# A change to a kernel

A Trainium2 kernel in Tile for eight cores. Each change is traced through the code before it is run; then its result is given, and at the end why.

## The inputs

From the reference program:

~~~python
kernel_name = 'mk_recurrent_d1_jaxref_r4_78e0d2'
~~~

The reference program's inputs, by name, type and shape, before any split over the cores:

~~~text
L0_attn_x: bfloat16 [8, 512, 512]
L0_attn_Wq: bfloat16 [512, 512]
L0_attn_Wk: bfloat16 [512, 512]
L0_attn_Wv: bfloat16 [512, 512]
L0_attn_Wo: bfloat16 [512, 512]
L0_attn_Wg1: bfloat16 [512, 32]
L0_attn_Wg2: bfloat16 [32, 512]
L0_attn_norm_weight: bfloat16 [512]
L0_ffn_gate_w: bfloat16 [16, 512]
L0_ffn_Wg: bfloat16 [16, 512, 128]
L0_ffn_Wu: bfloat16 [16, 512, 128]
L0_ffn_Wd: bfloat16 [16, 128, 512]
L0_ffn_sWg: bfloat16 [512, 128]
L0_ffn_sWu: bfloat16 [512, 128]
L0_ffn_sWd: bfloat16 [128, 512]
L0_ffn_shared_gate_w: bfloat16 [512, 1]
~~~

## The kernel

This version passes the check below. Lines that stand in the diff are not repeated here, as marked.

~~~python
from contextlib import ExitStack
import numpy as np
import ml_dtypes
import concourse.bass as bass
import concourse.tile as tile
from concourse import mybir
from concourse.libnrt import PhysicalAddress, logical_to_physical_core_id
from concourse.replica_groups import get_dma_mask_from_physical
BF = mybir.dt.bfloat16
F32 = mybir.dt.float32
ACT = mybir.ActivationFunctionType
ALU = mybir.AluOpType
D = 512
T = 512
H = 16
HD = 32
C = 128
# ... lines 18 to 23 stand in the diff
    bf = ml_dtypes.bfloat16
    slope = 2.0 ** (-8.0 * (np.arange(H) + 1.0) / H)
    half = HD // 2
    theta = 10000.0 ** (-2.0 * np.arange(half) / HD)
    ang = np.arange(T)[:, None] * theta[None, :]
    cos, sin = np.cos(ang), np.sin(ang)
    cos32 = np.concatenate([cos, cos], 1)
    sin32 = np.concatenate([-sin, sin], 1)
    p = np.arange(128)
    i = np.arange(C, dtype=np.float64)
    tab = {}
    tab["ident"] = np.eye(128)
    tab["ones"] = np.ones((128, 128))
# ... lines 37 to 42 stand in the diff
    tab["decq"] = np.stack([decq[4 * j + p // 32] for j in range(4)], 1).reshape(128, 4 * C)
    tab["deck"] = np.exp(-slope[None] * (C - 1.0 - i[:, None]))
    tab["mask"] = (p[:, None] // 32 == p[None] // 32).astype(np.float64)
    lam = np.exp(-slope * C)
    tab["lam"] = np.stack([lam[4 * j + p // 32] for j in range(4)], 1)
    diff = i[None, :] - i[:, None]
# ... lines 49 to 55 stand in the diff
            at += tab[k].shape[1]
        packs.append((np.concatenate([tab[k] for k in names], 1).astype(np.float32).astype(bf), off))
    return packs
def _rsqrt(nc, eng, pool, out, v, shape, steps):
# ... lines 60 to 73 stand in the diff
    x = ins["L0_attn_x"]
    packs = _tables()
    with ExitStack() as ctx:
        wp = ctx.enter_context(tc.tile_pool(name="wp", bufs=1))
        act = ctx.enter_context(tc.tile_pool(name="act", bufs=1))
        tmp = ctx.enter_context(tc.tile_pool(name="tmp", bufs=2))
        psA = ctx.enter_context(tc.tile_pool(name="psA", bufs=4, space=bass.MemoryType.PSUM))
        psM = ctx.enter_context(tc.tile_pool(name="psM", bufs=2, space=bass.MemoryType.PSUM))
        psC = ctx.enter_context(tc.tile_pool(name="psC", bufs=2, space=bass.MemoryType.PSUM))
        def bankA(shape, dt=F32):
            return psA.tile(shape, dt, name="A")
        def bankM(shape, dt=F32):
            return psM.tile(shape, dt, name="M")
        def bankC(shape, dt=F32):
            return psC.tile(shape, dt, name="C")
        xs = act.tile([128, NT, D], BF, name="xs")
        xv = x[0].rearrange("(c p) d -> p c d", p=128)
        const = {}
        def load_pack(i, eng):
            arr, off = packs[i]
            t = wp.tile(list(arr.shape), BF, name=f"pack{i}")
            eng.dma_start(out=t[:], in_=nc.inline_tensor(arr, name=f"ctab{i}")[:, :])
            for k, (a, n) in off.items():
                const[k] = t[:, a : a + n]
        def load_w(name, n):
# ... lines 99 to 110 stand in the diff
        nc.scalar.dma_start(out=gw16[:], in_=ins["L0_ffn_gate_w"][:, :])
        nc.sync.dma_start(out=xs[:, 2, :], in_=xv[:, 2, :])
# ... lines 113 to 147 stand in the diff
        rstd = act.tile([128, NT], F32, name="rstd")
        nmean = act.tile([128, NT], F32, name="nmean")
        xn = [tmp.tile([128, D], BF, name="xn", bufs=4) for _ in range(NT)]
        xT = act.tile([128, 4, T], BF, name="xT")
        xnT = act.tile([128, 4, T], BF, name="xnT")
        st = {}
        def stats(t):
            st[t] = tmp.tile([128, 6], F32, name="st", bufs=4)
            nc.vector.bn_stats(st[t][:], xs[:, t, :])
        def spread(ts):
            us = slice(ts[0], ts[-1] + 1)
            for t in ts:
                nc.vector.bn_aggr(mv[:, t, :], st[t][:])
            nc.scalar.activation(sd[:, us], mv[:, us, 1], ACT.Sqrt, bias=eps[:])
        def norm(ts):
            us = slice(ts[0], ts[-1] + 1)
            nc.vector.reciprocal(rstd[:, us], sd[:, us])
            for t in ts:
# ... lines 166 to 171 stand in the diff
            for c in range(4):
                nc.tensor.transpose(px[:, c, :], sv[:, c, :], ident)
            nc.scalar.copy(dst, px[:])
        kr = act.tile([128, NT, D], BF, name="kr")
        qr = {}
        qkT = act.tile([128, 2, 4, T], BF, name="qkT")
        qd = act.tile([128, 4, T], BF, name="qd")
        vs = act.tile([128, NT, D], BF, name="vs")
        vd = act.tile([128, 3, D], BF, name="vd")
        g1 = act.tile([HD, T], BF, name="g1")
        th = act.tile([128, NT, D], BF, name="th")
        qk = {}
        def proj(t, w):
            pp = bankA([128, D])
            for c in range(4):
                nc.tensor.matmul(pp[:], xnT[:, c, tsl[t]], w[:, c, :], start=c == 0, stop=c == 3)
            return pp
        def gate(t):
            pg = bankM([128, D])
            nc.tensor.matmul(pg[:], g1[:, tsl[t]], wg2[:], start=True, stop=True)
            nc.scalar.activation(th[:, t, :], pg[:], ACT.Tanh, scale=0.5)
        def proj_qk(t, a):
            if a == 0:
                qk[t] = tmp.tile([128, 2, D], BF, name="qks")
            nc.scalar.activation(qk[t][:, a, :], proj(t, (wq, wk)[a])[:], ACT.Silu)
        def rot(t):
            s = qk[t]
            t1 = s[:].rearrange("p q (h d) -> p (q h) d", d=HD)
            t2 = tmp.tile([128, 2 * H, 2, 16], BF, name="t2")
            sv = s[:].rearrange("p q (h a d) -> p (q h) a d", a=2, d=16)
            cosb = const["cos"][:, t * HD : (t + 1) * HD].unsqueeze(1).to_broadcast([128, 2 * H, HD])
            sk = const["sin"][:, t * HD : (t + 1) * HD].rearrange("p (a d) -> p a d", a=2)
            for a in range(2):
                nc.vector.tensor_mul(
                    t2[:, :, a, :], sv[:, :, 1 - a, :], sk[:, a, :].unsqueeze(1).to_broadcast([128, 2 * H, 16])
                )
            nc.vector.tensor_mul(t1, t1, cosb)
            qr[t] = tmp.tile([128, D], BF, name="qr")
            for a, dst in ((0, qr[t][:]), (1, kr[:, t, :])):
                hh = slice(a * H, a * H + H)
                nc.vector.tensor_add(
                    dst,
                    t1[:, hh].rearrange("p h d -> p (h d)"),
                    t2[:, hh].rearrange("p h a d -> p (h a d)"),
                )
        def qk_T(t):
            pT = bankC([128, 2, 4, 128], BF)
            for a in range(2):
                for j in range(4):
# ... lines 221 to 233 stand in the diff
                )
        gwT = act.tile([128, 4, E + 1], BF, name="gwT")
        csum = act.tile([128, E + 1], F32, name="csum")
# ... lines 237 to 249 stand in the diff
            transpose_x(xn[t][:], xnT[:, :, tsl[t]], bankC)
        def logits():
            pl = bankC([128, NT, 32])
            for t in range(NT):
                for c in range(4):
                    nc.tensor.matmul(pl[:, t, : E + 1], xT[:, c, tsl[t]], gwT[:, c, :], start=c == 0, stop=c == 3)
            for t in range(NT):
# ... lines 257 to 263 stand in the diff
                nc.vector.max_index(i8[:, t, :], m8[:, t, :], L[:, t, :E])
        ctx.enter_context(
            tc.manual_schedule(
                engines={mybir.EngineType.PE, mybir.EngineType.Activation, mybir.EngineType.DVE}
            )
        )
        nc.scalar.activation(sd[:, 0:1], eps[:], ACT.Sqrt)
        raw_T(0)
        stats(0)
        spread([0])
        stats(1)
        norm([0])
        raw_T(1)
        norm_T(0)
        pt = bankC([128, 4, E], BF)
        gv = gw16[:].rearrange("e (p c) -> e c p", c=4)
        for c in range(4):
            nc.tensor.transpose(pt[:, c, :], gv[:, c, :], ident[:E, :E])
        stats(2)
        stats(3)
        spread([1, 2, 3])
# ... lines 285 to 408 stand in the diff
            pT = bankC([128, 4, 128], BF)
            for b in range(4):
                nc.tensor.transpose(pT[:, b, :], hs[t][:, b].rearrange("p k g -> p (k g)"), ident)
            hT[t] = tmp.tile([128, 4, 128], BF, name="hT")
            nc.scalar.copy(hT[t][:], pT[:])
        def flip_shared(t):
            pT = bankC([128, 128], BF)
            nc.tensor.transpose(pT[:], hsh[t][:], ident)
            hshT[t] = tmp.tile([128, 128], BF, name="hshT")
            nc.scalar.copy(hshT[t][:], pT[:])
        def down(t):
            def go():
                parts = 2 if t == NT - 1 else 1
                n = D // parts
                for i in range(parts):
                    cols = slice(i * n, (i + 1) * n)
                    acc = bankC([128, n])
                    for b in range(4):
                        nc.tensor.matmul_sparse(
                            acc[:], hT[t][:, b, :], tagd[:, t, :], ed[:, :, b, cols], start=b == 0, stop=False
                        )
                    nc.tensor.matmul(acc[:], hshT[t][:], swd[:, cols], start=False, stop=True)
                    gs[t, i] = tmp.tile([128, n], BF, name="gs")
                    nc.scalar.activation(gs[t, i][:], acc[:], ACT.Silu)
# ... lines 433 to 457 stand in the diff
                    units.pop(0)()
        S = act.tile([128, 3, 4, 128], BF, name="S")
        dT = const["dT"].rearrange("p (h j t) -> p h j t", h=4, j=4)
        maskb = const["mask"].unsqueeze(1).to_broadcast([128, 4, 128])
        lamb = const["lam"].unsqueeze(2).to_broadcast([128, 4, 128])
        def state(c):
            pS = bankC([128, 4, 128])
            for j in range(4):
                js = slice(j * 128, (j + 1) * 128)
                nc.tensor.matmul(pS[:, j, :], kr[:, c, js], vd[:, c, js], start=True, stop=True)
# ... lines 468 to 480 stand in the diff
                    hp = slice(32 * h, 32 * h + 32)
                    nc.tensor.matmul(
                        psc[h][:, j, :], qkT[hp, 1, j, tsl[c]], qkT[hp, 0, j, tsl[c]], start=True, stop=True
                    )
            sc[c] = tmp.tile([128, 4, 4, C], BF, name="sc")
# ... lines 486 to 494 stand in the diff
                if c > 0:
                    nc.tensor.matmul(
                        po[:, j * 128 : (j + 1) * 128],
                        qd[:, j, tsl[c]],
                        S[:, c - 1, j, :],
                        start=True,
                        stop=True,
                        skip_group_check=True,
                    )
                for h in range(4):
                    hs_ = slice((4 * j + h) * HD, (4 * j + h + 1) * HD)
                    nc.tensor.matmul(
# ... lines 507 to 525 stand in the diff
            for j in range(4):
                nc.tensor.transpose(pT[:, j, :], ov[:, j * 128 : (j + 1) * 128], ident)
            oT[c] = tmp.tile([128, 4, 128], BF, name="oT")
            nc.scalar.copy(oT[c][:], pT[:])
        def wout(c):
            pw = bankC([128, D])
            for j in range(4):
                nc.tensor.matmul(pw[:], oT[c][:, j, :], wo[:, j, :], start=j == 0, stop=j == 3)
            nc.scalar.copy(th[:, c, :], pw[:])
            done.add(("att", c))
            if ("moe", c, 0) in done:
                final(c, 0, slice(0, D))
        ov = out.rearrange("b (c p) d -> p b c d", p=128)
        with tc.collective(replica_groups=[list(range(8))], shared_outs=[recv[:]], sems=NT + 1) as cc:
            sent = []
            def final(t, i, cols):
                if ("moe", t, i) not in done or ("att", t) not in done:
                    return
                g, n = gs[t, i], len(sent)
                nc.vector.tensor_mul(g[:], g[:], th[:, t, cols])
                nc.vector.tensor_add(xs[:, t, cols], g[:], xs[:, t, cols])
                for arm in tc.SwitchCoreId([mybir.EngineType.Pool], n=128):
                    rank = arm.logical % 8
                    dst = logical_to_physical_core_id(arm.logical - rank, arm.node_id_4, trn_type="TRN2")
                    pa = PhysicalAddress.from_phys(dst)
                    mask = get_dma_mask_from_physical(arm.pa.phys, dst)
                    if rank:
                        cc.remote_dma(
                            recv[:, rank - 1, t, cols],
                            xs[:, t, cols],
                            remote_sem=cc.sems[n],
                            pid=pa.pnc,
                            routing_id=pa.rid,
                            dma_engine_mask=mask,
                        )
                    else:
                        if not sent:
                            cc.wait_entry_barrier(synchronizes=[recv[:, 0, 0, :]])
                        cc.wait_inc(cc.sems[n], 3 * 16 + 4 * 8, acquire=[recv[:, :, t, cols]])
                sent.append(t)
                for arm in tc.SwitchCoreId([mybir.EngineType.SP], n=128):
# ... lines 567 to 591 stand in the diff
~~~

## The check

Each version is built for the chip and then run in the instruction-level simulator with its race detector on. The run must end, and the outputs must be finite and agree with the reference within bounds. A version can fail by a data race, a semaphore race, a deadlock, NaN or inf, wrong values, a read of memory that it has not written, or a refusal by the build. The simulator fills memory that was never written with NaN and refuses most reads of bytes that still belong to an earlier tile. Tile gives a tile its slot at its first write; tiles of one tag take their slots in the order in which the code first writes them, while other ready work may be reordered; a deadlock over slots is found when the kernel is built.

## Change 1, to the kernel above

~~~diff
--- before.py
+++ after.py
@@ -18,6 +18,7 @@
 NT = 4
 E = 16
 F = 128
+SL = 11
 def input_shard_spec():
     return {"L0_attn_x": (("core_a", "core_b", "hbm"), None, None)}
 def _tables():
@@ -37,6 +38,11 @@
     nib = np.zeros((128, 32))
     nib[p, (127 - p) // 4] = 16.0 ** ((127 - p) % 4)
     tab["nib"] = nib
+    tab["utri"] = (p[:, None] < p[None]).astype(np.float64)
+    tab["iota"] = np.tile(np.arange(128.0), (128, 1))
+    tab["thr"] = np.tile(128.0 * np.arange(8), (128, 1))
+    tab["tri"] = np.tile((np.arange(4)[None] < np.arange(4)[:, None]).astype(np.float64).reshape(1, 16), (128, 1))
+    tab["tok"] = p[:, None] + 128.0 * (np.arange(16)[None] // 4 % 2)
     tab["cos"] = cos32.reshape(NT, C, HD).transpose(1, 0, 2).reshape(C, NT * HD)
     tab["sin"] = sin32.reshape(NT, C, HD).transpose(1, 0, 2).reshape(C, NT * HD)
     decq = np.exp(-slope[:, None] * (i[None] + 1.0))
@@ -49,7 +55,7 @@
     dt = np.where(diff[None] >= 0, np.exp(-slope[:, None, None] * np.maximum(diff, 0)[None]), 0.0)
     tab["dT"] = dt.reshape(4, 4, C, C).transpose(2, 1, 0, 3).reshape(C, H * C)
     packs = []
-    for names in (["ident", "ones", "nib"], ["cos", "sin", "decq", "deck", "mask", "lam"], ["dT"]):
+    for names in (["ident"], ["ones", "nib", "utri", "iota", "thr", "tri", "tok"], ["cos", "sin", "decq", "deck", "mask", "lam"], ["dT"]):
         off, at = {}, 0
         for k in names:
             off[k] = (at, tab[k].shape[1])
@@ -60,14 +66,12 @@
     I32 = mybir.dt.int32
     y = pool.tile(shape, F32, name="rsy")
     a = pool.tile(shape, F32, name="rsa")
-    nc.vector.tensor_scalar(y[:].bitcast(I32), v.bitcast(I32), 1, None, ALU.arith_shift_right)
-    nc.vector.tensor_scalar(y[:].bitcast(I32), y[:].bitcast(I32), -1, 0x5F3759DF, ALU.mult, ALU.add)
+    yield eng.tensor_scalar(y[:].bitcast(I32), v.bitcast(I32), 1, None, ALU.arith_shift_right)
+    yield eng.tensor_scalar(y[:].bitcast(I32), y[:].bitcast(I32), -1, 0x5F3759DF, ALU.mult, ALU.add)
     for k in range(steps):
-        o = out if k == steps - 1 else y[:]
-        eng.tensor_mul(a[:], y[:], y[:])
-        eng.tensor_mul(a[:], a[:], v)
-        eng.tensor_scalar(a[:], a[:], -0.5, 1.5, ALU.mult, ALU.add)
-        eng.tensor_mul(o, a[:], y[:])
+        yield eng.tensor_mul(a[:], y[:], y[:])
+        yield eng.scalar_tensor_tensor(a[:], a[:], -0.5, v, ALU.mult, ALU.mult)
+        yield eng.scalar_tensor_tensor(out if k == steps - 1 else y[:], a[:], 1.5, y[:], ALU.add, ALU.mult)
 def kernel(tc, ins, outs):
     nc = tc.nc
     out = outs[0]
@@ -99,12 +103,15 @@
             t = wp.tile([128, 4, n], BF, name=name)
             nc.sync.dma_start(out=t[:], in_=ins[name][:, :].rearrange("(p c) n -> p c n", c=4))
             return t
-        xq = act.tile([128, 4, 4, T], BF, name="xq")
         eps = act.tile([128, 1], F32, name="eps")
         sd = act.tile([128, NT], F32, name="sd")
+        ex = act.tile([128, NT, 5, 4], BF, name="ex")
         nc.vector.memset(eps[:], 1e-5)
+        nc.gpsimd.memset(ex[:], 0.0)
         gw16 = wp.tile([E, D], BF, name="gw16")
         sgw = wp.tile([128, 4], BF, name="sgw")
+        qtag = wp.tile([128, 1], F32, name="qtag")
+        qtag_np = (17476.0 * (np.arange(128) // 32)).astype(np.float32).reshape(128, 1)
         nc.sync.dma_start(out=xs[:, 0, :], in_=xv[:, 0, :])
         load_pack(0, nc.scalar)
         nc.sync.dma_start(out=xs[:, 1, :], in_=xv[:, 1, :])
@@ -113,35 +120,38 @@
         nc.scalar.dma_start(out=xs[:, 3, :], in_=xv[:, 3, :])
         wq = load_w("L0_attn_Wq", D)
         nc.gpsimd.dma_start(out=sgw[:], in_=ins["L0_ffn_shared_gate_w"].rearrange("(p c) o -> p (c o)", c=4))
-        nc.gpsimd.memset(xq[:], 0.0)
+        load_pack(1, nc.scalar)
+        nc.gpsimd.dma_start(out=qtag[:], in_=nc.inline_tensor(qtag_np, name="qtagc")[:, :])
         wk = load_w("L0_attn_Wk", D)
-        load_pack(1, nc.sync)
         wv = load_w("L0_attn_Wv", D)
+        load_pack(2, nc.sync)
         wg1 = load_w("L0_attn_Wg1", HD)
         wg2 = wp.tile([HD, D], BF, name="wg2")
         nc.sync.dma_start(out=wg2[:], in_=ins["L0_attn_Wg2"][:, :])
-        eg = wp.tile([128, 4, 4, 4, F], BF, name="eg")
-        eu = wp.tile([128, 4, 4, 4, F], BF, name="eu")
-        ed = wp.tile([128, 4, 4, D], BF, name="ed")
-        def load_e(dst, name):
-            for j in range(4):
-                src = ins[name][4 * j : 4 * j + 4].rearrange("r (q g c) f -> g r q (c f)", q=4, c=4)
-                nc.sync.dma_start(out=dst[32 * j : 32 * j + 32].rearrange("g r q c f -> g r q (c f)"), in_=src)
-        load_e(eg, "L0_ffn_Wg")
-        load_pack(2, nc.sync)
+        eg = wp.tile([128, E, 4, F], BF, name="eg")
+        eu = wp.tile([128, E, 4, F], BF, name="eu")
+        for e in range(0, E, 2):
+            for dst, name in ((eg, "L0_ffn_Wg"), (eu, "L0_ffn_Wu")):
+                nc.sync.dma_start(
+                    out=dst[:, e : e + 2].rearrange("p e c f -> p e (c f)"),
+                    in_=ins[name][e : e + 2].rearrange("e (p c) f -> p e (c f)", c=4),
+                )
+        load_pack(3, nc.sync)
+        nw = wp.tile([128, 4], BF, name="nw")
+        nc.sync.dma_start(out=nw[:], in_=ins["L0_attn_norm_weight"].rearrange("(j p) -> p j", p=128))
         wo = wp.tile([128, 4, D], BF, name="wo")
         nc.sync.dma_start(out=wo[:], in_=ins["L0_attn_Wo"][:, :].rearrange("(j p) n -> p j n", p=128))
-        nw = wp.tile([128, 4], BF, name="nw")
-        nc.sync.dma_start(out=nw[:], in_=ins["L0_attn_norm_weight"].rearrange("(j p) -> p j", p=128))
-        load_e(eu, "L0_ffn_Wu")
         sw = wp.tile([128, 4, 2, F], BF, name="sw")
         nc.sync.dma_start(out=sw[:, :, 0], in_=ins["L0_ffn_sWg"].rearrange("(p c) n -> p c n", c=4))
         nc.sync.dma_start(out=sw[:, :, 1], in_=ins["L0_ffn_sWu"].rearrange("(p c) n -> p c n", c=4))
         swd = wp.tile([F, D], BF, name="swd")
         nc.sync.dma_start(out=swd[:], in_=ins["L0_ffn_sWd"][:, :])
+        ed = wp.tile([128, 4, 4, D], BF, name="ed")
         for j in range(4):
             src = ins["L0_ffn_Wd"][4 * j : 4 * j + 4].rearrange("r (b g) d -> g r b d", g=32)
             nc.sync.dma_start(out=ed[32 * j : 32 * j + 32], in_=src)
+        xrow = [nc.dram_tensor(f"xrow{h}", [256, D], BF) for h in range(2)]
+        hrow = [nc.dram_tensor(f"hrow{h}", [SL * 128, F], BF) for h in range(2)]
         ident = const["ident"]
         tsl = [slice(t * 128, (t + 1) * 128) for t in range(NT)]
         mv = act.tile([128, NT, 2], F32, name="mv")
@@ -166,6 +176,7 @@
                 nc.vector.tensor_scalar(
                     xn[t][:], xs[:, t, :], mv[:, t, 0:1], rstd[:, t : t + 1], ALU.subtract, ALU.mult
                 )
+                nc.gpsimd.dma_start(out=xrow[t // 2][t % 2 * 128 : t % 2 * 128 + 128, :], in_=xn[t][:])
         def transpose_x(src, dst, bank):
             px = bank([128, 4, 128], BF)
             sv = src.rearrange("t (p c) -> t c p", c=4)
@@ -221,13 +232,13 @@
                     nc.tensor.transpose(pT[:, a, j, :], (qr[t][:], kr[:, t, :])[a][:, j * 128 : (j + 1) * 128], ident)
             nc.scalar.copy(qkT[:, :, :, tsl[t]], pT[:])
             if t > 0:
-                nc.gpsimd.tensor_mul(
+                nc.vector.tensor_mul(
                     qd[:, :, tsl[t]], qkT[:, 0, :, tsl[t]], const["decq"].rearrange("p (j t) -> p j t", j=4)
                 )
         def proj_v(t):
             nc.scalar.copy(vs[:, t, :], proj(t, wv)[:])
             if t < 3:
-                nc.gpsimd.tensor_mul(
+                nc.vector.tensor_mul(
                     vd[:, t, :].rearrange("p (h d) -> p h d", d=HD),
                     vs[:, t, :].rearrange("p (h d) -> p h d", d=HD),
                     const["deck"].unsqueeze(2).to_broadcast([128, H, HD]),
@@ -237,13 +248,173 @@
         L = act.tile([128, NT, E + 1], F32, name="L")
         m8 = act.tile([128, NT, 8], F32, name="m8")
         i8 = act.tile([128, NT, 8], mybir.dt.uint32, name="i8")
+        I32, U16 = mybir.dt.int32, mybir.dt.uint16
+        AX = mybir.AxisListType.X
         dv = act.tile([128, NT, 4], F32, name="dv")
         sm = act.tile([128, NT], F32, name="sm")
         cw = act.tile([128, NT, 5], F32, name="cw")
-        ef = act.tile([128, NT, 4], BF, name="ef")
-        R = act.tile([128, NT * 4, 32], BF, name="R")
-        tagk = act.tile([128, NT, 4, 32], mybir.dt.uint16, name="tagk")
-        tagd = act.tile([128, NT, 32], mybir.dt.uint16, name="tagd")
+        ef = act.tile([128, NT, 4], F32, name="ef")
+        gf = act.tile([128, NT, 4], F32, name="gf")
+        e4 = act.tile([128, NT, 4], F32, name="e4")
+        oh = act.tile([128, NT, 4, 4], BF, name="oh")
+        big = act.tile([128, 2, 4, 8], F32, name="big")
+        tgl = act.tile([128, 2, 4], F32, name="tgl")
+        prod = act.tile([128, 2, 4, 4], F32, name="prod")
+        bs = act.tile([128, 2, 4], F32, name="bs")
+        posg = act.tile([128, NT, 4], F32, name="posg")
+        sl = act.tile([128, NT, 4, 4], F32, name="sl")
+        slot = act.tile([128, NT, 4], I32, name="slot")
+        tli = act.tile([128, 16], I32, name="tli")
+        psi = act.tile([128, 16], I32, name="psi")
+        tlf = act.tile([128, 16], F32, name="tlf")
+        psf = act.tile([128, 16], F32, name="psf")
+        oht = act.tile([128, 16, SL], BF, name="oht")
+        info = act.tile([128, 16, 2, SL], BF, name="info")
+        ohp = xT[:].rearrange("p c (a m) -> p (c a) m", m=128)
+        gidx = act.tile([128, 2, SL], I32, name="gidx")
+        e4s = act.tile([128, 2, SL], BF, name="e4s")
+        R = act.tile([128, 2 * SL, 32], BF, name="R")
+        Rd = act.tile([128, 16, 32], BF, name="Rd")
+        ge = act.tile([1, 2, SL, 3], F32, name="ge")
+        gr = act.tile([1, 2, SL], F32, name="gr")
+        goff = act.tile([1, 2, SL], I32, name="goff")
+        tags = act.tile([128, 2 * SL, 32], U16, name="tags")
+        tagd = act.tile([128, NT, 32], U16, name="tagd")
+        xg = {}
+        def select():
+            nc.vector.tensor_copy(ef[:], i8[:, :, :4])
+            nc.vector.tensor_scalar(gf[:], ef[:], 4.0, None, ALU.is_ge)
+            nc.vector.scalar_tensor_tensor(gf[:], ef[:], 8.0, gf[:], ALU.is_ge, ALU.add)
+            nc.vector.scalar_tensor_tensor(gf[:], ef[:], 12.0, gf[:], ALU.is_ge, ALU.add)
+            nc.vector.tensor_tensor(
+                oh[:],
+                gf[:].unsqueeze(3).to_broadcast([128, NT, 4, 4]),
+                const["iota"][:, :4].unsqueeze(1).unsqueeze(1).to_broadcast([128, NT, 4, 4]),
+                ALU.is_equal,
+            )
+            for k in range(4):
+                nc.vector.tensor_add(ex[:, :, k + 1, :], ex[:, :, k, :], oh[:, :, k, :])
+            pcnt = bankC([128, 24])
+            for t in range(NT):
+                o = pcnt[:, 4 * t : 4 * t + 4]
+                nc.tensor.matmul(o, const["utri"], ex[:, t, 4, :], start=True, stop=t % 2 == 0)
+                if t % 2:
+                    nc.tensor.matmul(o, const["ones"], ex[:, t - 1, 4, :], start=False, stop=True)
+            for h in range(2):
+                for u in range(2):
+                    nc.tensor.matmul(
+                        pcnt[:, 16 + 4 * h : 20 + 4 * h], const["ones"], ex[:, 2 * h + u, 4, :], start=u == 0, stop=u == 1
+                    )
+            nc.vector.tensor_tensor(
+                big[:].rearrange("p h g m -> p (h g) m"),
+                pcnt[:, 16:24].unsqueeze(2).to_broadcast([128, 8, 8]),
+                const["thr"].unsqueeze(1).to_broadcast([128, 8, 8]),
+                ALU.is_gt,
+            )
+            nc.vector.tensor_reduce(tgl[:], big[:], AX, ALU.add)
+            nc.vector.tensor_mul(
+                prod[:],
+                tgl[:].unsqueeze(2).to_broadcast([128, 2, 4, 4]),
+                const["tri"].rearrange("p (g h) -> p g h", g=4).unsqueeze(1).to_broadcast([128, 2, 4, 4]),
+            )
+            nc.vector.tensor_reduce(bs[:], prod[:], AX, ALU.add)
+            for h in range(2):
+                nc.vector.scalar_tensor_tensor(
+                    posg[:, 2 * h : 2 * h + 2, :],
+                    bs[:, h, :].unsqueeze(1).to_broadcast([128, 2, 4]),
+                    128.0,
+                    pcnt[:, 8 * h : 8 * h + 8].rearrange("p (u g) -> p u g", u=2),
+                    ALU.mult,
+                    ALU.add,
+                )
+            nc.vector.tensor_add(sl[:], ex[:, :, :4, :], posg[:].unsqueeze(2).to_broadcast([128, NT, 4, 4]))
+            nc.vector.tensor_mul(sl[:], sl[:], oh[:])
+            with nc.allow_low_precision("slot numbers are small integers"):
+                nc.vector.tensor_reduce(slot[:], sl[:], AX, ALU.add)
+            sf = slot[:].rearrange("p t k -> p (t k)")
+            nc.vector.tensor_scalar(psi[:], sf, 127, None, ALU.bitwise_and)
+            nc.vector.tensor_scalar(tli[:], sf, 7, None, ALU.arith_shift_right)
+            nc.vector.tensor_copy(psf[:], psi[:])
+            nc.vector.tensor_copy(tlf[:], tli[:])
+            nc.vector.scalar_tensor_tensor(e4[:], gf[:], -4.0, ef[:], ALU.mult, ALU.add)
+        def invert():
+            nc.vector.tensor_tensor(
+                oht[:],
+                tlf[:].unsqueeze(2).to_broadcast([128, 16, SL]),
+                const["iota"][:, :SL].unsqueeze(1).to_broadcast([128, 16, SL]),
+                ALU.is_equal,
+            )
+            for b, w in ((0, const["tok"]), (1, e4[:].rearrange("p t k -> p (t k)"))):
+                nc.vector.tensor_mul(info[:, :, b, :], oht[:], w.unsqueeze(2).to_broadcast([128, 16, SL]))
+            pinv = bankC([128, 2, 2, SL])
+            for a in range(16):
+                nc.vector.tensor_scalar(ohp[:, a, :], const["iota"], psf[:, a : a + 1], None, ALU.is_equal)
+                nc.tensor.matmul(pinv[:, a // 8], ohp[:, a, :], info[:, a], start=a % 8 == 0, stop=a % 8 == 7)
+                if a % 8 == 7:
+                    h = a // 8
+                    nc.vector.tensor_copy(gidx[:, h, :], pinv[:, h, 0, :])
+                    nc.vector.tensor_copy(e4s[:, h, :], pinv[:, h, 1, :])
+                    for i in range(SL):
+                        n = h * SL + i
+                        xg[n] = tmp.tile([128, D], BF, name="xgr", bufs=10)
+                        nc.gpsimd.indirect_dma_start(
+                            out=xg[n][:],
+                            out_offset=None,
+                            in_=xrow[h][:, :],
+                            in_offset=bass.IndirectOffsetOnAxis(ap=gidx[:, h, i : i + 1], axis=0),
+                        )
+        def tag_rows():
+            nc.vector.tensor_mul(
+                R[:],
+                const["nib"].unsqueeze(1).to_broadcast([128, 2 * SL, 32]),
+                e4s[:].rearrange("p h i -> p (h i)").unsqueeze(2).to_broadcast([128, 2 * SL, 32]),
+            )
+            nc.vector.tensor_mul(
+                Rd[:],
+                const["nib"].unsqueeze(1).to_broadcast([128, 16, 32]),
+                ef[:].rearrange("p t k -> p (t k)").unsqueeze(2).to_broadcast([128, 16, 32]),
+            )
+            nc.vector.tensor_tensor(
+                ge[:],
+                const["iota"][0:1, :SL].unsqueeze(1).unsqueeze(3).to_broadcast([1, 2, SL, 3]),
+                bs[0:1, :, 1:4].unsqueeze(2).to_broadcast([1, 2, SL, 3]),
+                ALU.is_ge,
+            )
+            nc.vector.tensor_reduce(gr[:], ge[:], AX, ALU.add)
+            nc.vector.tensor_scalar(goff[:], gr[:], 4.0, None, ALU.mult)
+        def tag_cols():
+            for h in range(2):
+                hs_ = slice(h * SL, h * SL + SL)
+                pt = bankC([128, SL, 32])
+                nc.tensor.matmul(
+                    pt[:].rearrange("p a i -> p (a i)"),
+                    const["ones"],
+                    R[:, hs_].rearrange("p a i -> p (a i)"),
+                    start=True,
+                    stop=True,
+                )
+                nc.vector.tensor_scalar(tags[:, hs_], pt[:], qtag[:], None, ALU.add)
+            pr = bankC([128, NT, 4, 32])
+            nc.tensor.matmul(
+                pr[:].rearrange("p t k i -> p (t k i)"),
+                const["ones"],
+                Rd[:].rearrange("p a i -> p (a i)"),
+                start=True,
+                stop=True,
+            )
+            for k in range(4):
+                kp = slice(32 * k, 32 * k + 32)
+                nc.vector.tensor_copy(tagd[kp], pr[kp, :, k, :])
+        def weights():
+            nc.vector.tensor_sub(dv[:], m8[:, :, :4], m8[:, :, 0:1].to_broadcast([128, NT, 4]))
+            nc.vector.tensor_mul(dv[:], dv[:], rstd[:].unsqueeze(2).to_broadcast([128, NT, 4]))
+            nc.vector.tensor_mul(cw[:, :, 4], L[:, :, E], rstd[:])
+            nc.scalar.activation(dv[:], dv[:], ACT.Exp)
+            nc.scalar.activation(cw[:, :, 4], cw[:, :, 4], ACT.Tanh, scale=0.5)
+            nc.vector.tensor_scalar(cw[:, :, 4], cw[:, :, 4], 0.5, 0.5, ALU.mult, ALU.add)
+            nc.vector.tensor_reduce(sm[:], dv[:], AX, ALU.add)
+            nc.vector.reciprocal(sm[:], sm[:])
+            nc.vector.tensor_mul(cw[:, :, :4], dv[:], sm[:].unsqueeze(2).to_broadcast([128, NT, 4]))
         def raw_T(t):
             transpose_x(xs[:, t, :], xT[:, :, tsl[t]], bankA)
         def norm_T(t):
@@ -257,7 +428,6 @@
                 nc.vector.scalar_tensor_tensor(
                     L[:, t, :], csum[:], nmean[:, t : t + 1], pl[:, t, : E + 1], ALU.mult, ALU.add
                 )
-            nc.vector.tensor_mul(L[:], L[:], rstd[:].unsqueeze(2).to_broadcast([128, NT, E + 1]))
             for t in range(NT):
                 nc.vector.max(m8[:, t, :], L[:, t, :E])
             for t in range(NT):
@@ -285,124 +455,115 @@
         raw_T(2)
         raw_T(3)
         norm([1, 2, 3])
+        nc.vector.tensor_scalar(nmean[:], mv[:, :, 0], -1.0, None, ALU.mult)
         proj_qk(0, 0)
         norm_T(1)
-        proj_qk(0, 1)
-        norm_T(2)
         nc.vector.tensor_copy(gwT[:, :, :E], pt[:])
         nc.vector.tensor_copy(gwT[:, :, E : E + 1], sgw[:].unsqueeze(2))
         pc = bankC([128, E + 1])
         for c in range(4):
             nc.tensor.matmul(pc[:], const["ones"], gwT[:, c, :], start=c == 0, stop=c == 3)
         nc.vector.tensor_copy(csum[:], pc[:])
-        nc.vector.tensor_scalar(nmean[:], mv[:, :, 0], -1.0, None, ALU.mult)
+        proj_qk(0, 1)
+        logits()
+        norm_T(2)
         proj_qk(1, 0)
         proj_qk(1, 1)
+        norm_T(3)
+        proj_qk(2, 0)
+        select()
+        proj_qk(2, 1)
+        proj_v(0)
+        proj_v(1)
+        invert()
         rot(0)
-        norm_T(3)
-        for q in range(4):
-            qp = slice(32 * q, 32 * q + 32)
-            nc.gpsimd.tensor_copy(xq[qp, q, :, :], xnT[qp, :, :])
-        proj_qk(2, 0)
-        proj_qk(2, 1)
+        proj_qk(3, 0)
+        proj_qk(3, 1)
+        tag_rows()
         rot(1)
         qk_T(0)
-        proj_qk(3, 0)
-        proj_qk(3, 1)
-        logits()
-        rot(2)
-        qk_T(1)
-        rot(3)
         pg1 = bankM([HD, T])
         for c in range(4):
             nc.tensor.matmul(pg1[:], wg1[:, c, :], xnT[:, c, :], start=c == 0, stop=c == 3)
         nc.scalar.copy(g1[:], pg1[:])
-        proj_v(0)
-        nc.vector.tensor_copy(ef[:], i8[:, :, :4])
-        nc.vector.tensor_mul(
-            R[:],
-            const["nib"].unsqueeze(1).to_broadcast([128, NT * 4, 32]),
-            ef[:].rearrange("p t k -> p (t k)").unsqueeze(2).to_broadcast([128, NT * 4, 32]),
-        )
-        qk_T(2)
-        proj_v(1)
+        proj_v(2)
+        tag_cols()
+        rot(2)
+        qk_T(1)
         gate(0)
         gate(1)
-        proj_v(2)
-        qk_T(3)
-        pr = bankC([128, NT, 4, 32])
-        nc.tensor.matmul(
-            pr[:].rearrange("p t k i -> p (t k i)"),
-            const["ones"],
-            R[:].rearrange("p a i -> p (a i)"),
-            start=True,
-            stop=True,
-        )
-        nc.vector.tensor_copy(tagk[:], pr[:])
-        for k in range(4):
-            kp = slice(32 * k, 32 * k + 32)
-            nc.vector.tensor_copy(tagd[kp], tagk[kp, :, k, :])
-        nc.vector.tensor_sub(dv[:], m8[:, :, :4], m8[:, :, 0:1].to_broadcast([128, NT, 4]))
         proj_v(3)
+        rot(3)
+        qk_T(2)
         gate(2)
         gate(3)
+        qk_T(3)
+        weights()
         nwf = act.tile([128, 4], F32, name="nwf")
         nc.vector.tensor_copy(nwf[:], nw[:])
         for j in range(4):
-            nc.vector.tensor_scalar(wo[:, j, :], wo[:, j, :], nwf[:, j : j + 1], None, ALU.mult)
-        nc.scalar.activation(dv[:], dv[:], ACT.Exp)
-        nc.scalar.activation(cw[:, :, 4], L[:, :, E], ACT.Tanh, scale=0.5)
-        nc.vector.tensor_scalar(cw[:, :, 4], cw[:, :, 4], 0.5, 0.5, ALU.mult, ALU.add)
-        nc.vector.tensor_reduce(sm[:], dv[:], mybir.AxisListType.X, ALU.add)
-        nc.vector.reciprocal(sm[:], sm[:])
-        nc.vector.tensor_mul(cw[:, :, :4], dv[:], sm[:].unsqueeze(2).to_broadcast([128, NT, 4]))
+            nc.scalar.mul(wo[:, j, :], wo[:, j, :], nwf[:, j : j + 1])
         recv = act.tile([128, 7, NT, D], BF, name="recv")
         hs = {}
-        hsh = {}
-        units = []
+        hsh, hg, xgT = {}, {}, {}
+        gs, hT, hshT = {}, {}, {}
         done = set()
-        live = {}
-        gs, hT, hshT = {}, {}, {}
-        def half(t, k, w):
-            def go():
-                if w == 0 and k == 0:
-                    hs[t] = tmp.tile([128, 4, 4, 32], BF, name="hs")
-                lone = t == NT - 1 and k > 1 and w == 1
-                if k % 2 == 0 or lone:
-                    live[w] = bankM([128, 2, F])
-                pm, n = live[w], 0
-                src, k0 = (eg, eu)[w], k - k % 2
-                for q in range(4):
-                    for c in range(4):
-                        nc.tensor.matmul_sparse(
-                            pm[:, k % 2, :],
-                            xq[:, q, c, tsl[t]],
-                            tagk[:, t, k, :],
-                            src[:, :, q, c, :],
-                            start=n == 0,
-                            stop=n == 15,
+        goffs = nc.values_load_multi_w_load_instructions(
+            goff[:].rearrange("p h i -> p (h i)"), engines=(mybir.EngineType.PE,), min_val=0, max_val=E - 4
+        )[1]
+        def slot_T(i):
+            px = bankC([128, 4, 128], BF)
+            sv = xg[i][:].rearrange("t (p c) -> t c p", c=4)
+            for c in range(4):
+                nc.tensor.transpose(px[:, c, :], sv[:, c, :], ident)
+            xgT[i] = tmp.tile([128, 4, 128], BF, name="xgT")
+            (nc.scalar.copy, nc.vector.tensor_copy)[i % 2](xgT[i][:], px[:])
+        def slot_unit(i):
+            h, l = divmod(i, SL)
+            if i == 0:
+                slot_T(0)
+            if i + 1 < 2 * SL:
+                slot_T(i + 1)
+            pm = bankM([128, 2, F])
+            for w, src in enumerate((eg, eu)):
+                for c in range(4):
+                    nc.tensor.matmul_sparse(
+                        pm[:, w, :],
+                        xgT[i][:, c, :],
+                        tags[:, i, :],
+                        src[:, bass.ds(goffs[i], 4), c, :],
+                        start=c == 0,
+                        stop=c == 3,
+                    )
+            sg = tmp.tile([128, F], BF, name="sg")
+            nc.scalar.activation(sg[:], pm[:, 0, :], ACT.Silu)
+            hr = tmp.tile([128, F], BF, name="hr", bufs=3)
+            nc.vector.tensor_mul(hr[:], pm[:, 1, :], sg[:])
+            nc.sync.dma_start(out=hrow[h][l * 128 : (l + 1) * 128, :], in_=hr[:])
+            if l == SL - 1:
+                for t in (2 * h, 2 * h + 1):
+                    hg[t] = tmp.tile([128, 4, F], BF, name="xn", bufs=4)
+                    for k in range(4):
+                        nc.gpsimd.indirect_dma_start(
+                            out=hg[t][:, k, :],
+                            out_offset=None,
+                            in_=hrow[h][:, :],
+                            in_offset=bass.IndirectOffsetOnAxis(ap=slot[:, t, k : k + 1], axis=0),
                         )
-                        n += 1
-                if k % 2 == 0 and not lone:
-                    return
-                if w == 0:
-                    live["sg"] = tmp.tile([128, 2, F], BF, name="sg")
-                    nc.scalar.activation(live["sg"][:], pm[:], ACT.Silu)
-                else:
-                    for i in (k % 2,) if lone else range(2):
-                        sv, pv = (a.rearrange("p (b g) -> p b g", g=32) for a in (live["sg"][:, i, :], pm[:, i, :]))
-                        nc.vector.scalar_tensor_tensor(
-                            hs[t][:, :, k0 + i, :], pv, cw[:, t, k0 + i : k0 + i + 1], sv, ALU.mult, ALU.mult
-                        )
-            return go
+        def weigh(t):
+            hs[t] = tmp.tile([128, 4, 4, 32], BF, name="hs")
+            for k in range(4):
+                nc.vector.tensor_scalar(
+                    hs[t][:, :, k, :], hg[t][:, k, :].rearrange("p (b g) -> p b g", g=32), cw[:, t, k : k + 1], None, ALU.mult
+                )
         def shared(t):
             def go():
-                pm = (bankC if t == NT - 1 else bankM)([128, 2, F])
+                pm = bankM([128, 2, F])
                 for c in range(4):
                     nc.tensor.matmul(pm[:], xnT[:, c, tsl[t]], sw[:, c], start=c == 0, stop=c == 3)
                 sg = tmp.tile([128, F], BF, name="sgs")
                 nc.scalar.activation(sg[:], pm[:, 0, :], ACT.Silu)
-                hsh[t] = tmp.tile([128, F], BF, name="hsh")
+                hsh[t] = tmp.tile([128, F], BF, name="hsh", bufs=4)
                 nc.vector.scalar_tensor_tensor(hsh[t][:], pm[:, 1, :], cw[:, t, 4:5], sg[:], ALU.mult, ALU.mult)
             return go
         def flip(t):
@@ -433,25 +594,7 @@
                     done.add(("moe", t, i))
                     final(t, i, cols)
             return go
-        def flips(t):
-            def go():
-                flip(t)
-                flip_shared(t)
-            return go
-        for t in range(NT):
-            last = t == NT - 1
-            own = [half(t, 0, 0), half(t, 1, 0), half(t, 0, 1), half(t, 1, 1)]
-            if t:
-                own.insert(1, flips(t - 1))
-                own.insert(3, down(t - 1))
-            if not last:
-                own.append(shared(t))
-            own += [half(t, 2, 0), half(t, 3, 0)]
-            if last:
-                own.append(shared(t))
-            own += [half(t, 2, 1), half(t, 3, 1)]
-            units += own
-        units += [flips(NT - 1), down(NT - 1)]
+        units = [lambda i=i: slot_unit(i) for i in range(2 * SL)]
         def fill(n):
             for _ in range(n):
                 if units:
@@ -468,13 +611,13 @@
             if c == 0:
                 nc.vector.tensor_mul(S[:, 0], pS[:], maskb)
             else:
-                a = tmp.tile([128, 4, 128], F32, name="sa", bufs=1)
-                b = tmp.tile([128, 4, 128], F32, name="sb", bufs=1)
-                nc.vector.tensor_mul(b[:], pS[:], maskb)
-                nc.gpsimd.tensor_mul(a[:], S[:, c - 1], lamb)
-                nc.vector.tensor_add(S[:, c], a[:], b[:])
+                a = tmp.tile([128, 4, 128], BF, name="sa", bufs=1)
+                nc.vector.tensor_mul(a[:], S[:, c - 1], lamb)
+                nc.vector.tensor_mul(S[:, c], pS[:], maskb)
+                nc.vector.tensor_add(S[:, c], S[:, c], a[:])
         sc, on, sq, oT = {}, {}, {}, {}
-        def scores(c):
+        def scores(c, steps=()):
+            steps = iter(steps)
             psc = [bankA([128, 4, C]) for _ in range(4)]
             for j in range(4):
                 for h in range(4):
@@ -486,9 +629,13 @@
             for h in range(4):
                 if h < 2:
                     nc.vector.tensor_mul(sc[c][:, h], psc[h][:], dT[:, h])
-                    continue
-                nc.scalar.copy(sc[c][:, h], psc[h][:])
-                (nc.vector, nc.gpsimd)[h - 2].tensor_mul(sc[c][:, h], sc[c][:, h], dT[:, h])
+                else:
+                    nc.scalar.copy(sc[c][:, h], psc[h][:])
+                    nc.vector.tensor_mul(sc[c][:, h], sc[c][:, h], dT[:, h])
+                for _ in range(3):
+                    next(steps, None)
+            for _ in steps:
+                pass
         def mix(c):
             po = bankC([128, D])
             for j in range(4):
@@ -507,19 +654,17 @@
                         po[:, hs_], sc[c][:, h, j, :], vs[:, c, hs_], start=c == 0, stop=True, skip_group_check=True
                     )
             on[c] = tmp.tile([128, D], BF, name="xg")
-            sq[c] = tmp.tile([128, D], BF, name="sq")
+            sq[c] = tmp.tile([128, D], BF, name="sq", bufs=1)
             nc.vector.scalar_tensor_tensor(on[c][:], th[:, c], 1.0, po[:], ALU.add, ALU.mult)
             nc.scalar.activation(sq[c][:], on[c][:], ACT.Square)
         def rms(c):
             v = tmp.tile([128, H], F32, name="ms")
             rr = tmp.tile([128, H], BF, name="rr")
-            nc.vector.tensor_reduce(
-                v[:], sq[c][:].rearrange("p (h d) -> p h d", d=HD), mybir.AxisListType.X, ALU.add
-            )
-            nc.vector.tensor_scalar(v[:], v[:], 1.0 / HD, 4e-6, ALU.mult, ALU.add)
-            _rsqrt(nc, nc.gpsimd, tmp, rr[:], v[:], [128, H], 2)
-            xg = on[c][:].rearrange("p (h d) -> p h d", d=HD)
-            nc.gpsimd.tensor_mul(xg, xg, rr[:].unsqueeze(2).to_broadcast([128, H, HD]))
+            yield nc.vector.tensor_reduce(v[:], sq[c][:].rearrange("p (h d) -> p h d", d=HD), AX, ALU.add)
+            yield nc.vector.tensor_scalar(v[:], v[:], 1.0 / HD, 4e-6, ALU.mult, ALU.add)
+            yield from _rsqrt(nc, nc.vector, tmp, rr[:], v[:], [128, H], 2)
+            xg_ = on[c][:].rearrange("p (h d) -> p h d", d=HD)
+            yield nc.vector.tensor_mul(xg_, xg_, rr[:].unsqueeze(2).to_broadcast([128, H, HD]))
         def flip_o(c):
             pT = bankC([128, 4, 128], BF)
             ov = on[c][:]
@@ -567,25 +712,30 @@
                     if arm.logical % 8 == 0:
                         nc.sync.dma_start(out=ov[:, 0, t, cols], in_=xs[:, t, cols])
                         nc.sync.dma_start(out=ov[:, 1:8, t, cols], in_=recv[:, :, t, cols])
+            def close(t):
+                weigh(t)
+                flip(t)
+                flip_shared(t)
+                down(t)()
             scores(0)
             fill(2)
             state(0)
             for c in range(NT):
                 mix(c)
-                fill(1)
+                fill(2)
                 if c < 3:
-                    scores(c + 1)
-                rms(c)
-                fill(2)
-                if 0 < c:
-                    flip_o(c - 1)
+                    scores(c + 1, rms(c))
+                else:
+                    for _ in rms(c):
+                        pass
                 if c < 2:
                     state(c + 1)
+                fill(2)
+                flip_o(c)
                 fill(1)
-                if 0 < c:
-                    wout(c - 1)
-            fill(2)
-            flip_o(3)
-            fill(1)
-            wout(3)
+                wout(c)
             fill(100)
+            for t in range(NT):
+                shared(t)()
+            for t in range(NT):
+                close(t)
~~~

### Trace

1. The hunks, in order.
   - `SL = 11`; tables `utri`, `iota`, `thr`, `tri`, `tok`; four packs in place of three.
   - `_rsqrt` becomes a generator.
   - `xq` goes; `ex`, `qtag` come. `eg`, `eu` become `[128, E, 4, F]`. DRAM rows `xrow`, `hrow`.
   - `norm` stores `xn` to `xrow`. The `qd` and `vd` multiplies move from GpSimd to VectorE.
   - `select`, `invert`, `tag_rows`, `tag_cols`, `weights`, with tags `xgr` (10 buffers) and several psC banks.
   - `logits` drops the `rstd` multiply; the prologue sequence of projections, rotations and transposes is reordered.
   - `half` units are replaced by `slot_unit`; `state`, `scores`, `rms`, the tail and `close` change.

2. Are the new tables exact in bf16? `iota` reaches 127, `tok` reaches 127 + 128 = 255, `thr` reaches 896 = 7 * 128. All fit in eight significant bits. Yes.

3. Are eleven slots per half enough? A half has 256 tokens with 4 picks, 1024 entries in four groups. The sum of four ceilings of count/128 is at most 8 + 3 = 11. The largest slot is 1407, inside `hrow` with `SL * 128` = 1408 rows. Closed.

4. Are the counts in `pcnt` disturbed by their shared bank? For t = 1 the `utri` matmul opens with `stop=t % 2 == 0` False and the `ones` matmul follows at once with `start=False`. No other `start=True` falls between them. The Trainium skill's PSUM page says that a first matmul clears the bits of the whole bank but not the data, so finished columns survive. The pair per `h` is also opened and closed in sequence. `ex` row 0 comes from `nc.gpsimd.memset(ex[:], 0.0)`. Closed.

5. Is the inverse map right? For a = 8 the matmul reopens the `pinv` bank, after a = 7 closed the first half, whose data stay. Empty slots sum to 0, hence token 0 and expert 0, valid indices. `ohp` lies over `xT`, whose printed reads are in `logits()`, written earlier. Closed on the printed lines.

6. Is the tag correct? Row group q needs nibble 4q + r; 4 * 0x1111 = 17476 matches `17476.0 * (np.arange(128) // 32)`. The maximum is 3 * 17476 + 3 * 4369 = 65535, which fits uint16. `pt` of `[128, SL, 32]` fp32 is 1408 bytes, under one bank. Closed.

7. `logits` without `rstd`: the scale is positive, so the order of experts within a token holds, and `weights` multiplies `dv` and `cw[:, :, 4]` by `rstd`. Closed.

8. The new prologue order, with tag `qks`. The line is `qk[t] = tmp.tile([128, 2, D], BF, name="qks")` with no `bufs`, in a pool of `bufs=2`. Its first writer is the ScalarE Silu in `proj_qk(t, 0)`; its last reader is in `rot(t)` on VectorE. Before the change the sequence was (0,0), (0,1), (1,0), (1,1), `rot(0)`, (2,0), (2,1), `rot(1)`, (3,0): each third tile had a rotation ahead of it.
   After the change it is (0,0), (0,1), (1,0), (1,1), `norm_T(3)`, (2,0), `select()`, (2,1), `proj_v(0)`, `proj_v(1)`, `invert()`, `rot(0)`. At (2,0) both slots belong to `qk[0]` and `qk[1]`. The Silu for `qk[2]` must therefore wait for `rot(0)` on VectorE.

9. Can VectorE reach `rot(0)` while ScalarE stands there? First `select()`: its matmuls on TensorE follow those of `proj(2, wq)`, which need only a psA bank. Earlier psA tiles were released by Silus already issued, so TensorE goes on. `pcnt` takes a psC bank freed by the ScalarE copy of `norm_T(2)`. `select()` therefore finishes.
   TensorE also fills psA with (2,0), (2,1), `proj_v(0)`, `proj_v(1)`: exactly four banks, no block there.

10. Next on VectorE are the multiplies moved in this diff. `proj_v(0)` now reads:
   `nc.scalar.copy(vs[:, t, :], proj(t, wv)[:])` and then, for `t < 3`, `nc.vector.tensor_mul(` into `vd[:, t, :]` from `vs[:, t, :]`.
   The copy is on ScalarE behind Silu (2,0) and Silu (2,1). The multiply is on VectorE ahead of the whole of `invert()` and `rot(0)`. So:
   - Silu (2,0) waits for a `qks` slot, that is for `rot(0)`;
   - `rot(0)` is behind the `vd[:, 0, :]` multiply on VectorE;
   - that multiply waits for the copy to `vs[:, 0, :]`;
   - that copy is behind Silu (2,0) on ScalarE.
   This is a closed cycle.

11. Could reordering break it? `tc.manual_schedule(` names `PE`, `Activation` and `DVE`, and is entered before the prologue, so the code order is taken as the order of these three engines. The Trainium skill's PSUM page says the ScalarE and VectorE queues are strict FIFO, so the chip cannot pass over the blocked head. With the multiply on GpSimd, as before, VectorE would have gone past it; the move to `nc.vector` and the later `rot(0)` together close the loop. Only a builder that reorders these named engines would escape.

12. The remaining places, briefly. `xgr` has 10 buffers for 22 gathers; the eleventh waits on GpSimd for the transposes of slot 0, and the printed prologue after it holds no GpSimd compute, so that wait alone makes no loop. `hg` takes `name="xn"` with four buffers, 1 KiB each as before, after the `xn` tiles were stored and transposed. `slot_T` uses psC one tile ahead, and each is drained by a copy directly after its transposes. `a` and `b` in `state` shrink, and `xq` of 16 KiB goes while `xgr` adds 10 KiB, so space shows no clear pressure.

13. Weighing. The arithmetic of steps 2 to 7 holds. The one fault is the cycle of steps 8 to 10, independent of data and timing once the three engines keep code order. It lies in slot allocation, so the build would meet it before anything runs. The forecast is a deadlock over the two `qks` slots.

Verdict before the run: it deadlocks (chance of passing: 6 in 100).

### Result

The version deadlocked.

~~~text
concourse.bass_interp.DeadlockException: Deadlock detected!
Tile qks_372 (needed by I-378, InstActivation from kernel.py::207) is waiting for a slot of tag 'qks' (without tag= or offset=, a tile's tag is its name) of pool 'tmp' (bufs=2); all of that tag's slots are held by qks_291, qks_353.
If the tiles on a line above must be live at the same time, raise bufs= for their tag or give some of them another tag.
Core 0, ins I-418, InstActivation from kernel.py::207 deadlocked waiting for instruction I-378, InstActivation from kernel.py::207 to start in instruction I-418
Core 0, ins I-424, InstTensorCopy from kernel.py::239 deadlocked waiting for instruction I-418, InstActivation from kernel.py::207 to start in instruction I-424
Core 0, ins I-425, InstTensorTensor from kernel.py::241 deadlocked waiting for instruction I-424, InstTensorCopy from kernel.py::239 to complete in instruction I-425
Core 0, ins I-431, InstTensorCopy from kernel.py::239 deadlocked waiting for instruction I-424, InstTensorCopy from kernel.py::239 to start in instruction I-431
Core 0, ins I-432, InstTensorTensor from kernel.py::241 deadlocked waiting for instruction I-431, InstTensorCopy from kernel.py::239 to complete in instruction I-432
Core 0, ins I-432, InstTensorTensor from kernel.py::241 deadlocked waiting for instruction I-425, InstTensorTensor from kernel.py::241 to start in instruction I-432
Core 0, ins I-433, InstTensorTensor from kernel.py::341 deadlocked waiting for instruction I-432, InstTensorTensor from kernel.py::241 to start in instruction I-433
Core 0, ins I-434, InstTensorTensor from kernel.py::348 deadlocked waiting for instruction I-433, InstTensorTensor from kernel.py::341 to complete in instruction I-434
Core 0, ins I-435, InstTensorTensor from kernel.py::348 deadlocked waiting for instruction I-433, InstTensorTensor from kernel.py::341 to complete in instruction I-435
Core 0, ins I-435, InstTensorTensor from kernel.py::348 deadlocked wa
~~~

## Trying a fix

Steps 8 to 10 found it: I-378 is Silu (2,0), waiting while qks_291 and qks_353 hold both slots. The chain I-418, I-424, I-425 holds VectorE before `rot(0)`. A repair must put `rot(0)` ahead of that Silu; `rot(1)` likewise moves ahead of (3,0), without a third buffer.

~~~diff
--- before.py
+++ after.py
@@ -471,4 +471,5 @@
         proj_qk(1, 1)
         norm_T(3)
+        rot(0)
         proj_qk(2, 0)
         select()
@@ -477,9 +478,8 @@
         proj_v(1)
         invert()
-        rot(0)
+        rot(1)
         proj_qk(3, 0)
         proj_qk(3, 1)
         tag_rows()
-        rot(1)
         qk_T(0)
         pg1 = bankM([HD, T])
~~~

`rot(0)` needs only Silus already written, so `qks` frees a slot before (2,0); `rot(1)` does the same before (3,0). The two `qr` tiles stay live until `qk_T(0)` and `qk_T(1)`, and `rot(2)` follows `qk_T(0)`, so two slots suffice. No space is added. The remaining risk is a fault that the deadlock hid, in the gathers, the DRAM rows, the register offsets or the tail. Chance of passing: 73 in 100.

The patched version passed the check.

The run confirms that the build no longer deadlocks over `qks` and that the check passes; the patched version was not run on a chip. The patch cures the fault. It gives up having `select()` and `invert()` ahead of `rot(0)` and `tag_rows()` ahead of `rot(1)` on VectorE. "must put `rot(0)` ahead of that Silu" is too strong: ahead of the first `vd` multiply would break the loop. The `rot(1)` move was not tested alone; by the printed code no loop needed it, since `tag_rows()`, the only VectorE work between `proj_qk(3, 0)` and the old `rot(1)`, waits for nothing on ScalarE behind that Silu.

## Why change 1 failed

The deciding rule, from `manual_schedule` and borne out by the message, is that code order holds within each named engine. A first write that waits for a slot therefore holds everything behind it on its engine, and the reader that frees the slot must not stand behind work which waits for any of that. Before the change `rot(0)` stood ahead of `proj_qk(2, 0)` and `rot(1)` ahead of `proj_qk(3, 0)`, so each new `qks` tile had its slot's last reader written first.

On a chip. The build stops while the instructions are being ordered, so no program exists and nothing reaches a chip.

The trace in hindsight. Steps 8 to 10 decided it.

Step 12 is false in "`a` and `b` in `state` shrink": `sa` goes from 2 KiB to 1 KiB, but `sb`, 2 KiB, is removed altogether.

Step 11 rested on a guess about the builder, that code order binds the three engines. The message bears it out for ScalarE and VectorE, where instructions wait for the one ahead to start; its printed lines show no TensorE instruction. The claim that the multiply on GpSimd would have let VectorE pass was not run.

The recounts hold: 8 + 3 = 11 tiles, last row 1407, tag maximum 52428 + 13107 = 65535, and 1408 bytes for `pt`. Step 3 calls 1407 the largest slot, but it is only a bound: four counts that sum to 1024 reach slot 1404 at most. The trace named no second fault, and the patched version, with both rotations moved earlier, showed none in the check.

To carry over. When a reordering under `manual_schedule` moves a tile's last reader later, count the tiles of its tag first written before that reader against `bufs`. If they are more than `bufs`, check whether any work ahead of the reader on its engine, moved there or not, waits, directly or through another engine, for the blocked first write or an instruction behind it.
